# A change to a kernel

A Trainium2 kernel in raw Bass. Each change is traced through the code before it is run; then its result is given, and at the end why.

## The inputs

From the reference program:

~~~python
kernel_name = 'mk_macaron_d1_jaxref_r8_b66e17'
~~~

The reference program's inputs, by name, type and shape:

~~~text
L0_attn_x: float32 [4, 512, 128]
L0_attn_ln1_g: float32 [128]
L0_attn_ln1_b: float32 [128]
L0_attn_wq: float32 [128, 128]
L0_attn_wk: float32 [128, 128]
L0_attn_wv: float32 [128, 128]
L0_attn_wo: float32 [128, 128]
L0_attn_ln2_g: float32 [128]
L0_attn_ln2_b: float32 [128]
L0_attn_w1: float32 [128, 512]
L0_attn_w2: float32 [512, 128]
L0_ffn_router_W: float32 [128, 8]
L0_ffn_router_b: float32 [8]
L0_ffn_W1: float32 [8, 128, 512]
L0_ffn_b1: float32 [8, 512]
L0_ffn_W2: float32 [8, 512, 128]
L0_ffn_b2: float32 [8, 128]
~~~

## The kernel

This version passes the check below. Parts that the changes do not touch are left out, as marked.

~~~python
import numpy as np
import concourse.bass as bass
from concourse import mybir
from contextlib import ExitStack
P = 128
D = 128
B = 4
S = 512
TOK = B * S
T = TOK // P
GT = S // P
NG = T // GT
NE = 8
F = 512
FC = F // P
H = 16
DH = D // H
# ... lines 18 to 29 stand in the diff
QBASE = 2.0 ** 23
W1_AT, B1_AT, B2_AT, W2_AT, EW = 0, F, F + FC, F + FC + D, F + FC + D + FC * D
CW = W2_AT
def bc(ap, shape):
    return ap.broadcast_to(list(shape))
def macaron_kernel(nc, x_d, g1_d, b1_d, wq_d, wk_d, wv_d, wo_d, g2_d, b2_d, w1_d, w2_d,
                   rw_d, rb_d, ew1_d, eb1_d, ew2_d, eb2_d, out_d):
    f32, bf16, f16 = mybir.dt.float32, mybir.dt.bfloat16, mybir.dt.float16
    i16, i32, u32 = mybir.dt.int16, mybir.dt.int32, mybir.dt.uint32
    ALU, ACT, AX = mybir.AluOpType, mybir.ActivationFunctionType, mybir.AxisListType.X
    x_v = x_d.rearrange("b (t p) d -> p (b t) d", p=P)
    out_v = out_d.rearrange("b (t p) d -> p (b t) d", p=P)
    xn_scr = nc.dram_tensor("xn_scratch", [TOK, D], f32, kind="Internal").ap()
# ... lines 43 to 48 stand in the diff
            return ctx.enter_context(nc.sbuf_tensor(name, shape, dt))
        def sem(name):
            return ctx.enter_context(nc.semaphore(name))
# ... lines 52 to 54 left out
        stat = sb("stat", [P, GT, 6])
        mv = sb("mv", [P, T, 2])
# ... lines 57 to 60 left out
        wq = sb("wq", [D, D])
        wkv = sb("wkv", [D, 2 * D])
        wo = sb("wo", [D, D])
        w1 = sb("w1", [D, F])
        w2 = sb("w2", [P, FC, D])
        rw = sb("rw", [D, NE])
        rwc = sb("rwc", [D, NE])
        avg = sb("avg", [P, P])
        rb = sb("rb", [P, NE])
        gb = sb("gb", [D, 4])
# ... lines 71 to 73 left out
        ones_bf = sb("ones_bf", [P, P], bf16)
        before = sb("before", [P, P], bf16)
# ... lines 76 to 78 left out
        ltE = sb("ltE", [P, NE, NE])
        rowid = sb("rowid", [P, P], f16)
        tileid = sb("tileid", [P, NT])
# ... lines 82 to 87 stand in the diff
        ex = sb("ex", [P, T, NE])
        key = sb("key", [P, T, NE])
        kmax = sb("kmax", [P, T])
        oh = sb("oh", [P, T, NE], bf16)
        psum_e = sb("psum_e", [P, T])
        gate = sb("gate", [P, T])
# ... lines 94 to 99 left out
        eidf = sb("eidf", [P, NT])
        eid = sb("eid", [P, NT], i32)
        v3 = sb("v3", [P, T, NE])
        pos = sb("pos", [P, T])
        qf = sb("qf", [P, T])
# ... lines 105 to 111 stand in the diff
        Xg = sb("Xg", [P, UNROLL, D])
        ewc_own = sb("ewc_own", [P, UNROLL, CW])
        xT = sb("xT", [D, RING, P])
        hT = sb("hT", [P, RING, F])
        ysb = sb("ysb", [P, NT, D])
        Yg = xnT
# ... lines 118 to 136 left out
        bank = [ctx.enter_context(nc.psum_tensor(f"bank{i}", [P, 512], f32)) for i in range(8)]
        x_in = [sem(f"x_in{g}") for g in range(NG)]
        rw_in = sem("rw_in")
        eb_in = sem("eb_in")
        w_in = sem("w_in")
        ew_in = sem("ew_in")
        const_ready = sem("const_ready")
        pool_chain = sem("pool_chain")
        dve_chain = sem("dve_chain")
# ... lines 146 to 149 left out
        stats_ready = sem("stats_ready")
# ... lines 151 to 159 left out
        ex_ready = sem("ex_ready")
        oh_ready = sem("oh_ready")
# ... lines 162 to 168 stand in the diff
        dst_ready = sem("dst_ready")
        g_in = [sem(f"g_in{u}") for u in range(UNROLL)]
        ewc_in = [sem(f"ewc_in{u}") for u in range(UNROLL)]
        xg_T = sem("xg_T")
        xT_ready = sem("xT_ready")
        h_ps = sem("h_ps")
        hT_ready = sem("hT_ready")
# ... lines 176 to 181 stand in the diff
        h1_half_ready = sem("h1_half_ready")
        h1T_ps = sem("h1T_ps")
# ... lines 184 to 215 left out
        PICKS = [[(0, 2), (2, 2)], [(g, 1) for g in range(NG)]]
        def picks(m, g=NG - 1):
            return m * len(PICKS[0]) + 1 + [first + n > g for first, n in PICKS[m]].index(True)
        LN = [(kind, b) for kind in ("m0", "a", "l", "m1") for b in range(B)]
        LN_AT = {k: i + 1 for i, k in enumerate(LN)}
        def uses(ahead):
            return len(range(ahead, NT, UNROLL))
        class Tile:
# ... lines 224 to 229 stand in the diff
                eng.wait_ge(xn_by_act, before + g + 1)
            else:
                eng.wait_ge(xn_ready, m * NG - before + g + 1 - LAST_BY_ACT[m])
# ... lines 233 to 238 left out
        def _(sp):
            for g in range(NG):
                sp.dma_start(x[:, g * GT:(g + 1) * GT, :], x_v[:, g * GT:(g + 1) * GT, :]).then_inc(x_in[g], 16)
            sp.dma_start(rw[:, :], rw_d).then_inc(rw_in, 16)
            sp.dma_start(rb[:, :], rb_d.unsqueeze(0).broadcast_to([P, NE])).then_inc(rw_in, 16)
            sp.dma_start(eb1r[:, :], eb1_d.rearrange("e (c p) -> (e c) p", p=P)).then_inc(eb_in, 16)
            sp.dma_start(ew[:, :, B2_AT:W2_AT], eb2_d.unsqueeze(0).broadcast_to([P, NE, D])).then_inc(ew_in, 16)
# ... lines 246 to 282 stand in the diff
                else:
                    sp.wait_ge(out_ready, n + 1)
                sp.dma_start(out_v[:, g * GT:(g + 1) * GT, :], x[:, g * GT:(g + 1) * GT, :]).then_inc(out_done, 16)
            sp.wait_ge(out_done, 16 * NG)
        @block.gpsimd
        def _(pool):
            chain = [0]
            def link(ins):
                chain[0] += 1
                ins.then_inc(pool_chain, 1)
                pool.wait_ge(pool_chain, chain[0])
            g = nc.gpsimd
            g.memset(ident[:, :], 0.0).then_inc(pool_chain, 1)
            g.memset(ones_bf[:, :], 1.0).then_inc(pool_chain, 1)
            g.memset(bmask[:, :, :], 1.0).then_inc(pool_chain, 1)
            g.memset(hmask[:, :], 1.0).then_inc(pool_chain, 1)
# ... lines 299 to 305 stand in the diff
                            pattern=[[-1, P]], channel_multiplier=1).then_inc(const_ready, 1)
            g.iota(prefer[:, :], [[-1, NE]], base=NE, channel_multiplier=0,
                   allow_small_or_imprecise_dtypes=True).then_inc(const_ready, 1)
            g.affine_select(out=before[:, :], in_=before[:, :], compare_op=ALU.is_gt, fill=0.0, base=0,
                            pattern=[[1, P]], channel_multiplier=-1).then_inc(const_ready, 1)
            g.affine_select(out=ltE[:, :, :], in_=ltE[:, :, :], compare_op=ALU.is_gt, fill=0.0, base=0,
                            pattern=[[1, NE], [-1, NE]], channel_multiplier=0).then_inc(const_ready, 1)
            def normaliser(at):
                kind, n = LN[at]
                pool.wait_ge(stats_ready, at + 1)
                a, ts = at % 2, slice(n * GT, (n + 1) * GT)
                v = mv[:, ts, 1:2]
                g.tensor_scalar(vin[:, a, :, 0:1], v, 1.0, EPS, ALU.mult, ALU.add).then_inc(pool_chain, 1)
                chain[0] += 1
                if kind == "l" or kind == "m0" and n < LAST_BY_ACT[0] or kind == "m1" and n < LAST_BY_ACT[1]:
                    g.tensor_scalar(nmean[:, a, :, :], mv[:, ts, 0:1], -1.0, None, ALU.mult).then_inc(pool_chain, 1)
                    chain[0] += 1
                    pool.wait_ge(pool_chain, chain[0])
                    link(g.tensor_tensor(out=rstd[:, ts, 0:1], in0=vin[:, a, :, 0:1], in1=mhalf[:, :, 0:1], op=ALU.pow))
                    g.tensor_tensor(out=shift[:, ts, 0:1], in0=rstd[:, ts, 0:1], in1=nmean[:, a, :, :],
                                    op=ALU.mult).then_inc(rstd_ready, 1)
                    return
                if kind != "a":
                    pool.wait_ge(pool_chain, chain[0])
# ... lines 330 to 332 left out
                g.tensor_scalar(vin[:, a, :, 1:2], v, 1.0 + EPS, EPS * EPS, ALU.mult, ALU.add).then_inc(pool_chain, 1)
                g.tensor_scalar(nmean[:, a, :, :], mv[:, ts, 0:1], -1.0, None, ALU.mult).then_inc(pool_chain, 1)
                chain[0] += 2
                pool.wait_ge(pool_chain, chain[0])
                for f, done in ((1, rstd_ready), (0, rstd0_ready)):
                    link(g.tensor_tensor(out=rstd[:, ts, f:f + 1], in0=vin[:, a, :, f:f + 1], in1=mhalf[:, :, f:f + 1],
                                         op=ALU.pow))
                    g.tensor_tensor(out=shift[:, ts, f:f + 1], in0=rstd[:, ts, f:f + 1], in1=nmean[:, a, :, :],
                                    op=ALU.mult).then_inc(done, 1)
            pool.wait_ge(const_ready, 2)
            for at in range(NG):
                normaliser(at)
            g.iota(rowid[:, :], [[1, P]], base=0, channel_multiplier=0,
                   allow_small_or_imprecise_dtypes=True).then_inc(const_ready, 1)
            g.iota(tileid[:, :], [[1, NT]], base=0, channel_multiplier=0,
                   allow_small_or_imprecise_dtypes=True).then_inc(const_ready, 1)
            link(g.iota(token1[:, :], [[P, T]], base=1, channel_multiplier=1,
# ... lines 350 to 355 stand in the diff
                g.affine_select(out=m_, in_=m_, compare_op=ALU.is_ge, fill=0.0, base=DH - 1,
                                pattern=[[-s_, n_] for s_, n_ in pat], channel_multiplier=-1).then_inc(const_ready, 1)
            g.memset(gelu_bias[:, :], -0.1 * HALF).then_inc(const_ready, 1)
            g.memset(vx[:, :, :, D:D + 1], 1.0).then_inc(ones_ready, 1)
            def move_rows(m):
                def gather(k):
                    if k >= UNROLL:
                        pool.wait_ge(xg_T, m * NT + k - UNROLL + 1)
                    g.indirect_dma_start(out=Xg[:, k % UNROLL, :], out_offset=None, in_=xn_scr,
                                         in_offset=bass.IndirectOffsetOnAxis(ap=srcu[:, k:k + 1], axis=0)
                                         ).then_inc(g_in[k % UNROLL], 16)
                def scatter(k):
# ... lines 368 to 387 stand in the diff
                g.tensor_tensor(out=x[:, ts, :], in0=Yg[:, ts, :], in1=x[:, ts, :], op=ALU.add).then_inc(done, 1)
            def residuals(b):
                pool.wait_ge(h2_ready, b + 1)
# ... lines 391 to 400 stand in the diff
                if b + 1 < B:
                    residuals(b + 1)
                normaliser(LN_AT["m1", b] - 1)
            move_rows(1)
            combine(1, POOL_GROUP, out_by_pool)
        @block.scalar
        def _(act):
            A = nc.scalar.activation
            def take_xn(m, g):
                act.wait_ge(xnT_ps, m * NG + g + 1)
                A(xnT[:, g * GT:(g + 1) * GT, :], bank[xn_bank(m, g)][:, :], ACT.Copy).then_inc(xnT_ready, 1)
            def exponentials(m):
                act.wait_ge(lg_ready, picks(m))
                A(ex[:, :, :], lg[:, :, :], ACT.Exp).then_inc(ex_ready, 1)
            def experts(m):
                for k in range(NT):
                    t = Tile(k)
                    act.wait_ge(h_ps, m * NT + 1 + t.k)
                    for c in range(FC):
                        last = A(hT[:, t.slot, c * P:(c + 1) * P], bank[2 + t.parity][:, c * P:(c + 1) * P],
                                 ACT.Relu, bias=ewc[t.ahead][:, B1_AT + c:B1_AT + c + 1])
                    last.then_inc(hT_ready, 1)
            def renormalise(m, g):
                act.wait_ge(rstd_ready, LN_AT[f"m{m}", g])
                for t in range(g * GT, (g + 1) * GT):
                    last = A(xn[:, t, :], x[:, t, :], ACT.Identity, scale=rstd[:, t, 0:1], bias=shift[:, t, 0:1])
# ... lines 427 to 436 left out
            for g in range(LAST_BY_ACT[0]):
                store_xn(g)
            exponentials(0)
            for g in range(LAST_BY_ACT[0], NG):
                store_xn(g)
            experts(0)
            act.wait_ge(w_in, 16 * 10)
            act.wait_ge(ones_ready, 1)
            def norm1(b):
                act.wait_ge(h1T_ps, b + 1)
                A(h1T[:, b % 2, :], bank[0][:, :], ACT.Identity, scale=gb[:, 0:1], bias=gb[:, 1:2]
                  ).then_inc(h1T_ready, 1)
            def normal1(b):
                act.wait_ge(rstd_ready, LN_AT["a", b])
                for t in range(b * GT, (b + 1) * GT if b else GT // 2):
                    last = A(h1[:, b % 2, t % GT, :], x[:, t, :], ACT.Identity, scale=rstd[:, t, 1:2], bias=shift[:, t, 1:2])
                last.then_inc(h1_ready, 1)
            def attention_input(b):
                act.wait_ge(rstd0_ready, b + 1)
                for t in range(b * GT, (b + 1) * GT):
                    last = A(xi[:, t, :], x[:, t, :], ACT.Identity, scale=rstd[:, t, 0:1], bias=shift[:, t, 0:1])
                last.then_inc(xi_ready, 1)
            def take_kv(b):
                s = b % 2
                act.wait_ge(k_ps, b + 1)
                A(ek[:, s, :, :], bank[3][:, :].rearrange("p (t d) -> p t d", d=D), ACT.Exp)
                A(rk[:, s, :, :], bank[3][:, :].rearrange("p (t d) -> p t d", d=D), ACT.Relu).then_inc(k_out, 1)
                act.wait_ge(v_ps, b + 1)
                A(vx[:, s, :, 0:D], bank[4][:, :].rearrange("p (t d) -> p t d", d=D), ACT.Copy).then_inc(v_out, 1)
            def take_q(b):
# ... lines 467 to 469 left out
                A(rq[:, s, :], bank[2][:, :], ACT.Relu).then_inc(q_out, 1)
            def normal2(b):
                act.wait_ge(rstd_ready, LN_AT["l", b])
# ... lines 473 to 490 left out
            for b in range(B):
# ... lines 492 to 503 left out
                A(attT[:, b % 2, :], bank[1][:, :], ACT.Copy).then_inc(attT_ready, 1)
# ... lines 505 to 528 left out
        def _(pe):
            mm = nc.tensor.matmul
            def keep_warm(n):
                for _ in range(n):
                    mm(bank[2][:, :], ones_bf[:, :], bc(ones_bf[:, :].unsqueeze(1), [P, 4, P]), start=True, stop=True)
            pe.wait_ge(const_ready, 2)
            keep_warm(WARM_START // 2)
            def turn_xn(m, g):
# ... lines 537 to 540 left out
                if g >= 2 - m:
                    pe.wait_ge(xnT_ready, m * NG + g - 1 + m)
# ... lines 543 to 546 left out
            def logits(m, g):
                pe.wait_ge(xnT_ready, m * NG + g + 1)
# ... lines 549 to 551 left out
                at = 0 if m else g % 2 * GT
                for j in range(GT):
                    last = mm(bank[logits_bank(m, g)][:, (at + j) * NE:(at + j + 1) * NE], xnT[:, g * GT + j, :], rwc[:, :], start=True, stop=True)
                last.then_inc(logits_ps, 1)
            def ranks(m):
# ... lines 557 to 581 stand in the diff
                    pe.wait_ge(g_in[t.ahead], 16 * (m * uses(t.ahead) + 1 + t.round))
                    nc.tensor.transpose(bank[t.parity][:, 0:P], Xg[:, t.ahead, :], ident[:, :]).then_inc(xg_T, 1)
                def up(k):
# ... lines 585 to 587 left out
                    for c in range(FC):
                        last = mm(bank[2 + t.parity][:, c * P:(c + 1) * P], ewc[t.ahead][:, c * P:(c + 1) * P],
                                  xT[:, t.slot, :], start=True, stop=True)
                    last.then_inc(h_ps, 1)
                def down(k):
                    t = Tile(k)
                    pe.wait_ge(hT_ready, m * NT + 1 + t.k)
                    if k + 1 == NT:
                        pe.wait_ge(y_ready, m * NT + t.k - 1)
                    for c in range(FC):
                        last = mm(bank[4 + t.parity][:, 0:D], hT[:, t.slot, c * P:(c + 1) * P],
                                  ew[:, bass.ds(e[k], 1), W2_AT + c * D:W2_AT + (c + 1) * D].squeeze(1), start=c == 0, stop=c == FC - 1)
# ... lines 600 to 612 left out
            mm(bank[4][:, 0:NE], avg[:, :], rw[:, :], start=True, stop=True).then_inc(rwmean_ps, 1)
            for g in range(NG):
                keep_warm(2)
                if g + 2 < NG:
                    turn_xn(0, g + 2)
                logits(0, g)
            pe.wait_ge(eb_in, 16)
# ... lines 620 to 640 stand in the diff
            keep_warm(WARM_STEP // 2)
            def turn1(b):
                pe.wait_ge(h1_ready, b + 1)
# ... lines 644 to 648 left out
            def keys_values(b):
# ... lines 650 to 652 left out
                for bk, at, done in ((3, 0, k_ps), (4, D, v_ps)):
                    for j in range(GT):
                        last = mm(bank[bk][:, j * D:(j + 1) * D], h1T[:, b % 2, j * P:(j + 1) * P],
                                  wkv[:, at:at + D], start=True, stop=True)
                    last.then_inc(done, 1)
            def queries(b):
                if b >= 1:
                    pe.wait_ge(q_out, b)
                mm(bank[2][:, :], wq[:, :], h1T[:, b % 2, :], start=True, stop=True).then_inc(q_ps, 1)
# ... lines 662 to 757 left out
        def _(dve):
            chain = [0]
            v = nc.vector
            def link(ins):
                chain[0] += 1
                ins.then_inc(dve_chain, 1)
                dve.wait_ge(dve_chain, chain[0])
            def later(ins):
                chain[0] += 1
                ins.then_inc(dve_chain, 1)
                return chain[0]
            def statistics(kind, n, src):
# ... lines 770 to 774 left out
                last.then_inc(stats_ready, 1)
                dve.wait_ge(stats_ready, LN_AT[kind, n])
# ... lines 777 to 782 left out
            def pick(m, g, n=1):
                ts, nt = slice(g * GT, (g + n) * GT), n * GT
                dve.wait_ge(logits_ps, m * NG + g + n)
                dve.wait_ge(rstd_ready, LN_AT[f"m{m}", g + n - 1])
                link(v.tensor_tensor(out=lg[:, ts, :],
                                     in0=bank[logits_bank(m, g)][:, 0:nt * NE].rearrange("p (t e) -> p t e", e=NE),
                                     in1=bc(rstd[:, ts, 0:1], [P, nt, NE]), op=ALU.mult))
                link(v.tensor_tensor(out=lg[:, ts, :], in0=lg[:, ts, :],
                                     in1=bc(rb[:, :].unsqueeze(1), [P, nt, NE]), op=ALU.add))
                link(v.tensor_reduce(lmax[:, ts], lg[:, ts, :], AX, ALU.max))
                v.tensor_tensor(out=lg[:, ts, :], in0=lg[:, ts, :], in1=bc(lmax[:, ts].unsqueeze(2), [P, nt, NE]),
                                op=ALU.subtract).then_inc(lg_ready, 1)
                dve.wait_ge(lg_ready, picks(m, g))
                if m == 0 and g == 0:
                    dve.wait_ge(const_ready, 3)
                link(v.scalar_tensor_tensor(out=key[:, ts, :], in0=lg[:, ts, :], scalar=0.0,
                                            in1=bc(prefer[:, :].unsqueeze(1), [P, nt, NE]),
                                            op0=ALU.is_ge, op1=ALU.mult))
                link(v.tensor_reduce(kmax[:, ts], key[:, ts, :], AX, ALU.max))
                v.tensor_tensor(out=oh[:, ts, :], in0=key[:, ts, :], in1=bc(kmax[:, ts].unsqueeze(2), [P, nt, NE]),
                                op=ALU.is_equal).then_inc(oh_ready, 1)
            def gates(m):
                dve.wait_ge(ex_ready, m + 1)
# ... lines 806 to 817 stand in the diff
                link(v.tensor_tensor(out=cm[:, :, :], in0=bc(cnt[:, :].unsqueeze(1), [P, NE, NE]), in1=ltE[:, :, :],
                                     op=ALU.mult))
                link(v.tensor_reduce(sx[:, :], cm[:, :, :], AX, ALU.add))
                send_done = later(v.tensor_tensor(out=send[:, :], in0=sx[:, :], in1=cnt[:, :], op=ALU.add))
                v3_done = later(v.scalar_tensor_tensor(
                    out=v3[:, :, :], in0=bc(sx[:, :].unsqueeze(1), [P, T, NE]), scalar=float(P),
                    in1=R[:, 0:T * NE].rearrange("p (t e) -> p t e", e=NE), op0=ALU.mult, op1=ALU.add))
                dve.wait_ge(dve_chain, send_done)
                ek_done = later(v.tensor_tensor(out=ek_c[:, :, :], in0=bc(tileid[:, :].unsqueeze(2), [P, NT, NE]),
                                                in1=bc(send[:, :].unsqueeze(1), [P, NT, NE]), op=ALU.is_ge))
                dve.wait_ge(dve_chain, v3_done)
                v3_done = later(v.tensor_tensor(out=v3[:, :, :], in0=v3[:, :, :], in1=oh[:, :, :], op=ALU.mult))
                dve.wait_ge(dve_chain, ek_done)
                eid_done = later(v.tensor_reduce(eidf[:, :], ek_c[:, :, :], AX, ALU.add))
                dve.wait_ge(dve_chain, v3_done)
                pos_done = later(v.tensor_reduce(pos[:, :], v3[:, :, :], AX, ALU.add))
                dve.wait_ge(dve_chain, eid_done)
                v.tensor_scalar(eid[:, :], eidf[:, :], NE - 1.0, None, ALU.min).then_inc(eid_ready, 1)
                dve.wait_ge(dve_chain, pos_done)
                link(v.tensor_scalar(qf[:, :], pos[:, :], 1.0 / P, -0.498046875, ALU.mult, ALU.add))
                link(v.tensor_scalar(qf[:, :], qf[:, :], MAGIC, MAGIC, ALU.add, ALU.subtract))
                link(v.scalar_tensor_tensor(out=rf[:, :], in0=qf[:, :], scalar=-float(P), in1=pos[:, :],
# ... lines 840 to 855 stand in the diff
                    dve.wait_ge(xg_T, m * NT + 1 + t.k)
                    v.tensor_copy(xT[:, t.slot, :], bank[t.parity][:, 0:P]).then_inc(xT_ready, 1)
                def take_y(k):
                    t = Tile(k)
                    dve.wait_ge(y_ps, m * NT + 1 + t.k)
                    v.tensor_tensor(out=ysb[:, t.k, :], in0=bank[4 + t.parity][:, 0:D],
                                    in1=ewc[t.ahead][:, B2_AT:W2_AT], op=ALU.add).then_inc(y_ready, 1)
                take_x(0)
                take_x(1)
                for k in range(NT):
# ... lines 866 to 873 stand in the diff
                return last
            def begin0(g):
                dve.wait_ge(x_in[g], 16)
                statistics("m0", g, x)
            def renormalise(m, g):
                dve.wait_ge(rstd_ready, LN_AT[f"m{m}", g])
# ... lines 880 to 883 left out
            v.tensor_tensor(out=rwc[:, :], in0=rw[:, :], in1=bank[4][:, 0:NE], op=ALU.subtract).then_inc(rwc_ready, 1)
# ... lines 885 to 891 left out
            v.tensor_copy(ew[:, :, B1_AT:B2_AT], bank[7][:, 0:NE * FC].rearrange("p (e c) -> p e c", c=FC)
                          ).then_inc(ebias_ready, 1)
# ... lines 894 to 903 stand in the diff
            def phi_k(b):
                s = b % 2
# ... lines 906 to 909 left out
                dve.wait_ge(q_out, b + 1)
                phi(phiq[:, s, :], eq[:, s, :], rq[:, s, :], phiq_ready)
# ... lines 912 to 918 stand in the diff
                v.tensor_scalar(KVm[:, s, D:D + H], hmask[:, :], bank[5][:, D:D + 1], None, ALU.mult
                                ).then_inc(KVm_ready, 1)
            def divide(b):
# ... lines 922 to 924 left out
                for j in range(2):
                    last = v.tensor_scalar(den[:, s, 2 * j:2 * j + 2, :], nd[j][:, :, D:D + H], 1e-6, None, ALU.add)
                link(last)
                link(v.reciprocal(rden[:, s, :, :], den[:, s, :, :]))
                for j in range(2):
                    ts = slice(2 * j, 2 * j + 2)
                    last = v.tensor_tensor(
                        out=att[:, s, ts, :].rearrange("p t (h e) -> p t h e", e=DH),
                        in0=nd[j][:, :, 0:D].rearrange("p t (h e) -> p t h e", e=DH),
                        in1=bc(rden[:, s, ts, :].unsqueeze(3), [P, 2, H, DH]), op=ALU.mult)
# ... lines 935 to 957 left out
            dve.wait_ge(rstd_ready, LN_AT["a", 0])
# ... lines 959 to 980 left out
            for b in range(B):
# ... lines 982 to 987 left out
                v.tensor_tensor(out=x[:, b * GT:(b + 1) * GT, :],
                                in0=bank[6 + b % 2][:, :].rearrange("p (t d) -> p t d", d=D),
                                in1=xi[:, b * GT:(b + 1) * GT, :], op=ALU.add).then_inc(x3_ready, 1)
# ... lines 991 to 997 left out
            for g in range(NG):
                if g != POOL_GROUP:
                    combine(1, g).then_inc(out_ready, 1)
# ... lines 1001 to 1022 left out
~~~

## The check

Each version is built for the chip and then run in the instruction-level simulator with its race detector on. The run must end, and the outputs must be finite and agree with the reference within bounds. A version can fail by a data race, a semaphore race, a deadlock, NaN or inf, wrong values, a read of memory that it has not written, or a refusal by the build. The simulator fills memory that was never written with NaN and refuses most reads of bytes that still belong to an earlier tile.

## Change 1, to the kernel above

~~~diff
--- before.py
+++ after.py
@@ -18,12 +18,19 @@
 LEVELS = 256
 HALF = LEVELS // 2
 NT = (TOK + NE * (P - 1)) // P
+HALVES = 2
+HT = T // HALVES
+HGT = NG // HALVES
+NV = HALVES * NE
+TPE = TOK // P
+EARLY = (TOK // HALVES + NE * (P - 1)) // P
 UNROLL = 8
 RING = 4
 FIRST = 2
 AHEAD = UNROLL + 2
 LAST_BY_ACT = (2, 3)
 POOL_GROUP = 1
+BEGIN0 = NT - 3
 WARM_START, WARM_FRONT, WARM_ROUTE, WARM_GATHER, WARM_STEP, WARM_TAIL = 14, 6, 16, 14, 6, 10
 EPS = 1e-5
 MAGIC = 1.5 * 2.0 ** 23
@@ -43,6 +50,8 @@
     y_scr = nc.dram_tensor("y_scratch", [TOK + NT * P, D], f32, kind="Internal").ap()
     xn_scr_v = xn_scr.rearrange("(t p) d -> p t d", p=P)
     y_scr_v = y_scr[0:TOK, :].rearrange("(t p) d -> p t d", p=P)
+    slot_scr = nc.dram_tensor("slot_scratch", [NT * P, D], f32, kind="Internal").ap()
+    slot_scr_v = slot_scr.rearrange("(k p) d -> p k d", p=P)
     ctx = ExitStack()
     with ctx:
         def sb(name, shape, dt=f32):
@@ -82,6 +91,11 @@
         token1 = sb("token1", [P, T])
         padrow = sb("padrow", [P, NT])
         mhalf = sb("mhalf", [P, GT, 2])
+        ecap = sb("ecap", [P, NE])
+        sel_end = sb("sel_end", [NV, HALVES, NE])
+        sel_step = sb("sel_step", [NV, NV])
+        add_step = sb("add_step", [NV, 2])
+        ones_v = sb("ones_v", [NV, P])
         xnT = sb("xnT", [D, T, P])
         lg = sb("lg", [P, T, NE])
         lmax = sb("lmax", [P, T])
@@ -105,7 +119,14 @@
         rf = sb("rf", [P, T])
         empty = sb("empty", [P, NT])
         inq = sb("inq", [P, T, NT], f16)
-        inqt = sb("inqt", [P, T, NT], f16)
+        csb = sb("csb", [P, NV])
+        tcol = sb("tcol", [NV, 1])
+        steps = sb("steps", [NV, 2])
+        inv = sb("inv", [NV, NT])
+        code = sb("code", [P, NT])
+        kq = sb("kq", [P, T, NT])
+        ktok = sb("ktok", [P, T])
+        posu = sb("posu", [P, T], u32)
         inr = sb("inr", [P, T, P], f16)
         srcu = sb("srcu", [P, NT], u32)
         dstu = sb("dstu", [P, NT], u32)
@@ -162,7 +183,14 @@
         rank_ps = sem("rank_ps")
         eid_ready = sem("eid_ready")
         inq_ready = sem("inq_ready")
-        inqt_ready = sem("inqt_ready")
+        csb_ready = sem("csb_ready")
+        counts_ps = sem("counts_ps")
+        tcol_ready = sem("tcol_ready")
+        steps_ps = sem("steps_ps")
+        inv_ready = sem("inv_ready")
+        code_ps = sem("code_ps")
+        code_ready = sem("code_ready")
+        posu_ready = sem("posu_ready")
         inr_ready = sem("inr_ready")
         src_ps = sem("src_ps")
         src_ready = sem("src_ready")
@@ -176,6 +204,9 @@
         y_ps = sem("y_ps")
         y_ready = sem("y_ready")
         y_scattered = sem("y_scattered")
+        y_stored = [sem(f"y_stored{h}") for h in range(HALVES)]
+        w2_in = sem("w2_in")
+        yb_in = [sem(f"yb_in{g}") for g in range(NG)]
         yg_in = [sem(f"yg_in{g}") for g in range(NG)]
         combined = sem("combined")
         h1_ready = sem("h1_ready")
@@ -224,6 +255,8 @@
             def __init__(self, k):
                 self.k, self.parity, self.slot = k, k % 2, k % RING
                 self.ahead, self.round = k % UNROLL, k // UNROLL
+        def load_list(eng, table, most):
+            return nc.values_load_multi_w_load_instructions(table[0:1, 0:NT], [eng.engine], min_val=0, max_val=most)[1]
         def wait_xn(eng, m, g):
             before = sum(LAST_BY_ACT[:m])
             if g < LAST_BY_ACT[m]:
@@ -246,37 +279,45 @@
             sp.dma_start(ew[:, :, W1_AT:W1_AT + F], ew1_d.rearrange("e p f -> p e f")).then_inc(ew_in, 16)
             for e in range(NE):
                 sp.dma_start(ew[:, e, W2_AT:EW].rearrange("p (c d) -> p c d", d=D),
-                             ew2_d[e, :, :].rearrange("(c p) d -> p c d", p=P)).then_inc(ew_in, 16)
-            for dst, src in ((wq[:, :], wq_d), (wkv[:, 0:D], wk_d), (wkv[:, D:2 * D], wv_d), (wo[:, :], wo_d),
-                             (w1[:, :], w1_d), (w2[:, :, :], w2_d.rearrange("(c p) d -> p c d", p=P))):
-                sp.dma_start(dst, src).then_inc(w_in, 16)
-            for j, v in enumerate((g1_d, b1_d, g2_d, b2_d)):
-                sp.dma_start(gb[:, j:j + 1], v.rearrange("(d a) -> d a", a=1)).then_inc(w_in, 16)
+                             ew2_d[e, :, :].rearrange("(c p) d -> p c d", p=P)).then_inc(w2_in, 16)
+            attention_weights = [(wq[:, :], wq_d), (wkv[:, 0:D], wk_d), (wkv[:, D:2 * D], wv_d), (wo[:, :], wo_d),
+                             (w1[:, :], w1_d), (w2[:, :, :], w2_d.rearrange("(c p) d -> p c d", p=P))]
+            attention_weights += [(gb[:, j:j + 1], v.rearrange("(d a) -> d a", a=1))
+                                  for j, v in enumerate((g1_d, b1_d, g2_d, b2_d))]
             for m in range(2):
                 for g in range(NG if m else 0):
                     wait_xn(sp, m, g)
                     sp.dma_start(xn_scr_v[:, g * GT:(g + 1) * GT, :],
                                  xn[:, g * GT:(g + 1) * GT, :]).then_inc(xn_stored, 16)
-                def expert(t):
-                    return sp.value_load(eid[0:1, t.k:t.k + 1], min_val=0, max_val=NE - 1)
                 def load_weights(t, e):
                     sp.dma_start(ewc[t.ahead], ew[:, bass.ds(e, 1), 0:CW].squeeze(1)).then_inc(ewc_in[t.ahead], 16)
+                def store_slots(k):
+                    sp.dma_start(slot_scr_v[:, k, :], ysb[:, k, :]).then_inc(y_stored[k >= EARLY], 16)
                 sp.wait_ge(eid_ready, m + 1)
+                experts = load_list(sp, eid, NE - 1)
                 if m == 0:
-                    sp.wait_ge(ew_in, 16 * (2 + NE))
+                    sp.wait_ge(ew_in, 16 * 2)
                     sp.wait_ge(ebias_ready, 1)
                 for k in range(NT):
                     t = Tile(k)
-                    e = expert(t)
                     if k == FIRST:
                         sp.wait_ge(src_ready, m + 1)
                     if k >= UNROLL:
                         sp.wait_ge(y_ready, m * NT + 1 + k - UNROLL)
-                    load_weights(t, e)
-                sp.wait_ge(y_scattered, 16 * NT * (m + 1))
-                for g in range(NG):
-                    sp.dma_start(Yg[:, g * GT:(g + 1) * GT, :],
-                                 y_scr_v[:, g * GT:(g + 1) * GT, :]).then_inc(yg_in[g], 16)
+                        if m == 0:
+                            store_slots(k - UNROLL)
+                    load_weights(t, experts[k])
+                    if m == 0 and 0 <= k - UNROLL < len(attention_weights):
+                        sp.dma_start(*attention_weights[k - UNROLL]).then_inc(w_in, 16)
+                if m == 0:
+                    for k in range(NT - UNROLL, NT):
+                        sp.wait_ge(y_ready, 1 + k)
+                        store_slots(k)
+                else:
+                    sp.wait_ge(y_scattered, 16 * NT)
+                    for g in range(NG):
+                        sp.dma_start(Yg[:, g * GT:(g + 1) * GT, :],
+                                     y_scr_v[:, g * GT:(g + 1) * GT, :]).then_inc(yg_in[g], 16)
             for n, g in enumerate([g for g in range(NG) if g != POOL_GROUP] + [POOL_GROUP]):
                 if g == POOL_GROUP:
                     sp.wait_ge(out_by_pool, 1)
@@ -299,7 +340,12 @@
             g.memset(ltE[:, :, :], 1.0).then_inc(pool_chain, 1)
             g.memset(before[:, :], 1.0).then_inc(pool_chain, 1)
             g.memset(avg[:, :], 1.0 / D).then_inc(pool_chain, 1)
-            chain[0] += 7
+            g.memset(sel_end[:, :, :], 1.0).then_inc(pool_chain, 1)
+            g.memset(sel_step[:, :], 0.0).then_inc(pool_chain, 1)
+            g.memset(add_step[:, 0:1], 0.0).then_inc(pool_chain, 1)
+            g.memset(add_step[:, 1:2], float(TPE)).then_inc(pool_chain, 1)
+            g.memset(ones_v[:, :], 1.0).then_inc(pool_chain, 1)
+            chain[0] += 12
             g.memset(mhalf[:, :, :], -0.5).then_inc(const_ready, 1)
             pool.wait_ge(pool_chain, chain[0])
             g.affine_select(out=ident[:, :], in_=ident[:, :], compare_op=ALU.not_equal, fill=1.0, base=0,
@@ -350,6 +396,19 @@
                    allow_small_or_imprecise_dtypes=True))
             g.iota(padrow[:, :], [[P, NT]], base=TOK + 1, channel_multiplier=1,
                    allow_small_or_imprecise_dtypes=True).then_inc(const_ready, 1)
+            g.iota(ecap[:, :], [[TOK, NE]], base=0, channel_multiplier=0,
+                   allow_small_or_imprecise_dtypes=True).then_inc(const_ready, 1)
+            link(g.affine_select(out=sel_end[:, :, :], in_=sel_end[:, :, :], compare_op=ALU.is_ge, fill=0.0, base=0,
+                                 pattern=[[NE, HALVES], [1, NE]], channel_multiplier=-1))
+            g.affine_select(out=sel_end[:, :, :], in_=sel_end[:, :, :], compare_op=ALU.is_gt, fill=0.0, base=NV,
+                            pattern=[[-NV, HALVES], [-1, NE]], channel_multiplier=1).then_inc(const_ready, 1)
+            link(g.affine_select(out=sel_step[:, :], in_=sel_step[:, :], compare_op=ALU.not_equal, fill=-1.0, base=0,
+                                 pattern=[[-1, NV]], channel_multiplier=1))
+            g.affine_select(out=sel_step[:, :], in_=sel_step[:, :], compare_op=ALU.not_equal, fill=1.0, base=NE - 1,
+                            pattern=[[-1, NV]], channel_multiplier=1).then_inc(const_ready, 1)
+            g.affine_select(out=add_step[:, 1:2], in_=add_step[:, 1:2], compare_op=ALU.not_equal,
+                            fill=-float(TPE * (NE - 1)), base=-(NE - 1), pattern=[[0, 1]], channel_multiplier=1
+                            ).then_inc(const_ready, 1)
             for m_, pat in ((bmask[:, :, :], [[-DH, H], [0, DH]]), (hmask[:, :], [[-DH, H]])):
                 link(g.affine_select(out=m_, in_=m_, compare_op=ALU.is_ge, fill=0.0, base=0,
                                      pattern=pat, channel_multiplier=1))
@@ -368,20 +427,32 @@
                     pool.wait_ge(y_ready, m * NT + k + 1)
                     g.indirect_dma_start(out=y_scr, out_offset=bass.IndirectOffsetOnAxis(ap=dstu[:, k:k + 1], axis=0),
                                          in_=ysb[:, k, :], in_offset=None).then_inc(y_scattered, 16)
-                pool.wait_ge(inq_ready, m + 1)
-                g.tensor_tensor(out=inqt[:, :, :], in0=inq[:, :, :], in1=bc(token1[:, :].unsqueeze(2), [P, T, NT]),
-                                op=ALU.mult).then_inc(inqt_ready, 1)
+                if m == 0:
+                    pool.wait_ge(code_ready, 1)
+                    link(g.tensor_scalar(eidf[:, :], code[:, :], 1.0 / TPE, 0.5 / TPE - 0.5, ALU.mult, ALU.add))
+                    link(g.tensor_scalar(eidf[:, :], eidf[:, :], MAGIC, MAGIC, ALU.add, ALU.subtract))
+                    g.tensor_scalar(eid[:, :], eidf[:, :], NE - 1.0, None, ALU.min).then_inc(eid_ready, 1)
                 pool.wait_ge(xn_stored, 16 * NG * (m + 1))
                 pool.wait_ge(src_ready, m + 1)
+                if m == 0:
+                    for k in range(NT):
+                        gather(k)
+                    return
                 for k in range(AHEAD):
                     gather(k)
-                pool.wait_ge(dst_ready, m + 1)
+                pool.wait_ge(dst_ready, 1)
                 for k in range(NT):
                     scatter(k)
                     if k + AHEAD < NT:
                         gather(k + AHEAD)
+            def bring_back(group):
+                here = slot_scr[0:(EARLY if group < HGT else NT) * P, :]
+                for t in range(group * GT, (group + 1) * GT):
+                    g.indirect_dma_start(out=Yg[:, t, :], out_offset=None, in_=here,
+                                         in_offset=bass.IndirectOffsetOnAxis(ap=posu[:, t:t + 1], axis=0)
+                                         ).then_inc(yb_in[group], 16)
             def combine(m, group, done):
-                pool.wait_ge(yg_in[group], 16 * (m + 1))
+                pool.wait_ge(yg_in[group] if m else yb_in[group], 16 if m else 16 * GT)
                 ts = slice(group * GT, (group + 1) * GT)
                 link(g.tensor_tensor(out=Yg[:, ts, :], in0=Yg[:, ts, :], in1=bc(gate[:, ts].unsqueeze(2), [P, GT, D]),
                                      op=ALU.mult))
@@ -391,10 +462,17 @@
                 g.tensor_tensor(out=xi[:, b * GT:(b + 1) * GT, :], in0=xi[:, b * GT:(b + 1) * GT, :],
                                 in1=x[:, b * GT:(b + 1) * GT, :], op=ALU.add).then_inc(res_ready, 1)
             move_rows(0)
+            pool.wait_ge(posu_ready, 1)
+            pool.wait_ge(y_stored[0], 16 * EARLY)
+            for group in range(HGT):
+                bring_back(group)
             for at in range(NG, NG + 2 * B):
-                if at == NG + 2:
-                    combine(0, 2, combined)
-                    combine(0, 3, combined)
+                if at == NG + HGT:
+                    pool.wait_ge(y_stored[1], 16 * (NT - EARLY))
+                    for group in range(HGT, NG):
+                        bring_back(group)
+                    for group in range(HGT, NG):
+                        combine(0, group, combined)
                 normaliser(at)
             residuals(0)
             for b in range(B):
@@ -557,25 +635,36 @@
                 R = bank[3]
                 pe.wait_ge(oh_ready, picks(m))
                 pe.wait_ge(const_ready, 4)
+                def blocks(t):
+                    return T - t + (t < HT)
                 def spread(t):
-                    n = T - t
-                    return bc(oh[:, t, :].unsqueeze(1), [P, n, NE])
-                mm(R[:, NE:(T + 1) * NE], ones_bf[:, :], spread(0), start=True, stop=False, skip_group_check=True)
+                    return bc(oh[:, t, :].unsqueeze(1), [P, blocks(t), NE])
+                mm(R[:, NE:(1 + blocks(0)) * NE], ones_bf[:, :], spread(0), start=True, stop=False, skip_group_check=True)
                 mm(R[:, 0:NE], before[:, :], oh[:, 0, :], start=False, stop=False, skip_group_check=True)
                 mm(R[:, NE:T * NE], before[:, :], oh[:, 1:T, :], start=False, stop=False, skip_group_check=True)
                 for t in range(1, T):
-                    last = mm(R[:, (t + 1) * NE:(T + 1) * NE], ones_bf[:, :], spread(t),
+                    last = mm(R[:, (t + 1) * NE:(t + 1 + blocks(t)) * NE], ones_bf[:, :], spread(t),
                               start=False, stop=t == T - 1, skip_group_check=True)
                 last.then_inc(rank_ps, 1)
+            def tile_list():
+                pe.wait_ge(csb_ready, 2)
+                mm(bank[5][0:NV, 0:1], csb[:, :], avg[:, 0:1], start=True, stop=True).then_inc(counts_ps, 1)
+                keep_warm(1)
+                pe.wait_ge(tcol_ready, 1)
+                mm(bank[5][0:NV, 2:3], sel_end[:, :, :].rearrange("v h e -> v (h e)"), tcol[:, :], start=True, stop=True)
+                mm(bank[5][0:NV, 3:4], sel_step[:, :], tcol[:, :], start=True, stop=True).then_inc(steps_ps, 1)
+                keep_warm(2)
+                pe.wait_ge(inv_ready, 1)
+                mm(bank[6][:, 0:NT], ones_v[0:NV - 1, :], inv[0:NV - 1, :], start=True, stop=True).then_inc(code_ps, 1)
             def sources(m):
-                pe.wait_ge(inqt_ready, m + 1)
+                pe.wait_ge(inq_ready, m + 1)
                 for t in range(T):
                     pe.wait_ge(inr_ready, m * T + t + 1)
-                    last = mm(bank[4][:, 0:NT], inr[:, t, :], inqt[:, t, :], start=t == 0, stop=t == T - 1)
+                    last = mm(bank[4][:, 0:NT], inr[:, t, :], inq[:, t, :], start=t == 0, stop=t == T - 1)
                 last.then_inc(src_ps, 1)
             def load_experts(m):
                 pe.wait_ge(eid_ready, m + 1)
-                return [pe.value_load(eid[0:1, k:k + 1], min_val=0, max_val=NE - 1) for k in range(NT)]
+                return load_list(pe, eid, NE - 1)
             def experts(m, e):
                 def turn(k):
                     t = Tile(k)
@@ -620,21 +709,16 @@
             nc.tensor.transpose(bank[7][:, 0:NE * FC], eb1r[:, :], ident[0:NE * FC, 0:NE * FC]).then_inc(eb1_T, 1)
             keep_warm(8)
             ranks(0)
-            keep_warm(WARM_ROUTE)
+            keep_warm(2)
+            tile_list()
+            keep_warm(WARM_ROUTE // 2)
             sources(0)
             e = load_experts(0)
             keep_warm(WARM_GATHER // 2)
+            pe.wait_ge(w2_in, 16 * NE)
             experts(0, e)
             pe.wait_ge(w_in, 16 * 10)
-            keep_warm(WARM_STEP)
-            pe.wait_ge(y_ready, NT)
-            keep_warm(WARM_STEP)
-            pe.wait_ge(y_scattered, 16 * NT)
-            keep_warm(WARM_STEP)
-            pe.wait_ge(yg_in[0], 16)
-            keep_warm(WARM_STEP)
-            pe.wait_ge(yg_in[NG - 1], 16)
-            keep_warm(WARM_STEP)
+            keep_warm(WARM_STEP // 2)
             pe.wait_ge(stats_ready, LN_AT["a", 0])
             keep_warm(WARM_STEP)
             pe.wait_ge(rstd_ready, LN_AT["a", 0])
@@ -806,12 +890,59 @@
                 link(v.tensor_reduce(psum_e[:, :], ex[:, :, :], AX, ALU.add))
                 link(v.reciprocal(gate[:, :], psum_e[:, :]))
                 link(v.tensor_scalar(gate[:, :], gate[:, :], 0.5, None, ALU.mult))
+            def row_hits(tiles):
+                for t in tiles:
+                    v.tensor_scalar(inr[:, t, :], rowid[:, :], rf[:, t:t + 1], token1[:, t:t + 1],
+                                    ALU.is_equal, ALU.mult).then_inc(inr_ready, 1)
+            def list_sources(m):
+                dve.wait_ge(src_ps, m + 1)
+                v.tensor_scalar(srcu[:, :], bank[4][:, 0:NT], 1.0, 0.0, ALU.subtract, ALU.max).then_inc(src_ready, 1)
+            def route0(R):
+                v.tensor_copy(csb[:, 0:NE], R[:, (T + 1) * NE:(T + 2) * NE]).then_inc(csb_ready, 1)
+                v.tensor_copy(csb[:, NE:NV], R[:, T * NE:(T + 1) * NE]).then_inc(csb_ready, 1)
+                link(v.tensor_tensor(out=v3[:, :, :], in0=R[:, 0:T * NE].rearrange("p (t e) -> p t e", e=NE),
+                                     in1=bc(ecap[:, :].unsqueeze(1), [P, T, NE]), op=ALU.add))
+                v3_done = later(v.tensor_tensor(out=v3[:, :, :], in0=v3[:, :, :], in1=oh[:, :, :], op=ALU.mult))
+                dve.wait_ge(counts_ps, 1)
+                link(v.tensor_scalar(tcol[:, :], bank[5][0:NV, 0:1], 1.0 / P, (P - 1.0) / P - 0.498046875,
+                                     ALU.mult, ALU.add))
+                v.tensor_scalar(tcol[:, :], tcol[:, :], MAGIC, MAGIC, ALU.add, ALU.subtract).then_inc(tcol_ready, 1)
+                dve.wait_ge(dve_chain, v3_done)
+                link(v.tensor_reduce(pos[:, :], v3[:, :, :], AX, ALU.add))
+                link(v.tensor_scalar(qf[:, :], pos[:, :], 1.0 / P, -0.498046875, ALU.mult, ALU.add))
+                dve.wait_ge(steps_ps, 1)
+                steps_done = later(v.tensor_tensor(out=steps[:, :], in0=bank[5][0:NV, 2:4], in1=add_step[:, :], op=ALU.add))
+                qf_done = later(v.tensor_scalar(qf[:, :], qf[:, :], MAGIC, MAGIC, ALU.add, ALU.subtract))
+                dve.wait_ge(dve_chain, steps_done)
+                v.tensor_scalar(inv[:, :], tileid[0:NV, :], steps[:, 0:1], steps[:, 1:2], ALU.is_ge, ALU.mult
+                                ).then_inc(inv_ready, 1)
+                dve.wait_ge(dve_chain, qf_done)
+                link(v.scalar_tensor_tensor(out=rf[:, :], in0=qf[:, :], scalar=-float(P), in1=pos[:, :],
+                                            op0=ALU.mult, op1=ALU.add))
+                row_hits(range(2))
+                dve.wait_ge(code_ps, 1)
+                v.tensor_tensor(out=code[:, :], in0=bank[6][:, 0:NT], in1=tileid[:, :], op=ALU.add
+                                ).then_inc(code_ready, 1)
+                dve.wait_ge(code_ready, 1)
+                v.tensor_tensor(out=inq[:, :, :], in0=bc(code[:, :].unsqueeze(1), [P, T, NT]),
+                                in1=bc(qf[:, :].unsqueeze(2), [P, T, NT]), op=ALU.is_equal).then_inc(inq_ready, 1)
+                row_hits(range(2, T))
+                list_sources(0)
+                link(v.tensor_tensor(out=kq[:, :, :], in0=inq[:, :, :], in1=bc(tileid[:, :].unsqueeze(1), [P, T, NT]),
+                                     op=ALU.mult))
+                link(v.tensor_reduce(ktok[:, :], kq[:, :, :], AX, ALU.add))
+                v.scalar_tensor_tensor(out=posu[:, :], in0=ktok[:, :], scalar=float(P), in1=rf[:, :],
+                                       op0=ALU.mult, op1=ALU.add).then_inc(posu_ready, 1)
+                gates(0)
             def route(m):
                 dve.wait_ge(oh_ready, picks(m))
                 dve.wait_ge(rank_ps, m + 1)
                 if m == 0:
-                    dve.wait_ge(const_ready, 8)
+                    dve.wait_ge(const_ready, 12)
                 R = bank[3]
+                if m == 0:
+                    route0(R)
+                    return
                 link(v.tensor_scalar(ncnt[:, :], R[:, T * NE:(T + 1) * NE], 1.0 / P, (P - 1.0) / P - 0.498046875,
                                      ALU.mult, ALU.add))
                 link(v.tensor_scalar(cnt[:, :], ncnt[:, :], MAGIC, MAGIC, ALU.add, ALU.subtract))
@@ -840,16 +971,13 @@
                                             op0=ALU.mult, op1=ALU.add))
                 v.tensor_tensor(out=inq[:, :, :], in0=bc(tileid[:, :].unsqueeze(1), [P, T, NT]),
                                 in1=bc(qf[:, :].unsqueeze(2), [P, T, NT]), op=ALU.is_equal).then_inc(inq_ready, 1)
-                for t in range(T):
-                    v.tensor_scalar(inr[:, t, :], rowid[:, :], rf[:, t:t + 1], None, ALU.is_equal).then_inc(inr_ready, 1)
-                dve.wait_ge(src_ps, m + 1)
-                M = bank[4][:, 0:NT]
-                v.tensor_scalar(srcu[:, :], M, 1.0, 0.0, ALU.subtract, ALU.max).then_inc(src_ready, 1)
-                link(v.scalar_tensor_tensor(out=empty[:, :], in0=M, scalar=0.0, in1=padrow[:, :],
+                row_hits(range(T))
+                list_sources(1)
+                link(v.scalar_tensor_tensor(out=empty[:, :], in0=bank[4][:, 0:NT], scalar=0.0, in1=padrow[:, :],
                                             op0=ALU.is_equal, op1=ALU.mult))
-                v.scalar_tensor_tensor(out=dstu[:, :], in0=M, scalar=1.0, in1=empty[:, :],
+                v.scalar_tensor_tensor(out=dstu[:, :], in0=bank[4][:, 0:NT], scalar=1.0, in1=empty[:, :],
                                        op0=ALU.subtract, op1=ALU.add).then_inc(dst_ready, 1)
-                gates(m)
+                gates(1)
             def experts(m):
                 def take_x(k):
                     t = Tile(k)
@@ -866,8 +994,25 @@
                     if k + 2 < NT:
                         take_x(k + 2)
                     take_y(k)
+                    if m == 0 and k >= BEGIN0:
+                        begin_first(k - BEGIN0)
+            combine_done = {}
+            def begin_first(j):
+                if j == 0:
+                    dve.wait_ge(yb_in[0], 16 * GT)
+                if j < GT:
+                    combine_done[j] = later(v.scalar_tensor_tensor(out=x[:, j, :], in0=Yg[:, j, :], scalar=gate[:, j:j + 1],
+                                                                   in1=x[:, j, :], op0=ALU.mult, op1=ALU.add))
+                if j >= 1:
+                    dve.wait_ge(dve_chain, combine_done[j - 1])
+                    stat_done = later(v.bn_stats(stat[:, j - 1, :], x[:, j - 1, :]))
+                if j == GT:
+                    dve.wait_ge(dve_chain, stat_done)
+                    for t in range(GT):
+                        last = v.bn_aggr(mv[:, t, :], stat[:, t, :])
+                    last.then_inc(stats_ready, 1)
             def combine(m, g):
-                dve.wait_ge(yg_in[g], 16 * (m + 1))
+                dve.wait_ge(yg_in[g] if m else yb_in[g], 16 if m else 16 * GT)
                 for t in range(g * GT, (g + 1) * GT):
                     last = v.scalar_tensor_tensor(out=x[:, t, :], in0=Yg[:, t, :], scalar=gate[:, t:t + 1],
                                                   in1=x[:, t, :], op0=ALU.mult, op1=ALU.add)
@@ -894,10 +1039,15 @@
             route(0)
             experts(0)
             def begin(b):
-                if b < 2:
+                if b == 0:
+                    for j in range(NT - BEGIN0, GT + 1):
+                        begin_first(j)
+                    dve.wait_ge(stats_ready, LN_AT["a", 0])
+                    return
+                if b < HGT:
                     link(combine(0, b))
                 else:
-                    dve.wait_ge(combined, b - 1)
+                    dve.wait_ge(combined, b - HGT + 1)
                 statistics("a", b, x)
             def phi(dst, e, r, done):
                 v.scalar_tensor_tensor(out=dst, in0=e, scalar=1.0, in1=r, op0=ALU.min, op1=ALU.add).then_inc(done, 1)
@@ -912,7 +1062,7 @@
             def mask_kv(b):
                 s = b % 2
                 if b == 0:
-                    dve.wait_ge(const_ready, 11)
+                    dve.wait_ge(const_ready, 15)
                 dve.wait_ge(kvsum_ps, b + 1)
                 v.tensor_tensor(out=KVm[:, s, 0:D], in0=bank[5][:, 0:D], in1=bmask[:, :, :].rearrange("p h e -> p (h e)"),
                                 op=ALU.mult)
~~~

### Trace

1. The hunks, in order.
- Constants: HALVES=2, HT=8, HGT=2, NV=16, TPE=16, EARLY=2040//128=15, BEGIN0=NT-3=20 (NT=3064//128=23).
- DRAM `slot_scr`; SBUF `ecap`, `sel_end`, `sel_step`, `add_step`, `ones_v`, `csb` … `posu` added; `inqt` dropped.
- Semaphores: csb/counts/tcol/steps/inv/code/posu, `y_stored[2]`, `w2_in`, `yb_in[4]` added.
- `load_list` replaces single value loads.
- SP: W2 on `w2_in`, attention weights inside the tile loop, slot stores for m=0, Yg loads for m=1 only.
- Pool: five memsets, new selects, m=0 `eid`, gathers without scatters, `bring_back`.
- PE: extra R block, `tile_list` on banks 5 and 6, `sources` on `inq`.
- DVE: `route0`, weighted `row_hits`, `begin_first`, const_ready 12 and 15.

2. Constant counts. The Pool memsets on `pool_chain` before the wait are ident, ones_bf, bmask, hmask, ltE, before, avg, which is 7, plus five new: `chain[0] += 12` agrees. The `const_ready` order is mhalf 1, ident 2, prefer 3, before 4, ltE 5, rowid 6, tileid 7, padrow 8, ecap 9, sel_end 10, sel_step 11, add_step 12, bmask 13, hmask 14, gelu_bias 15. DVE waits for 12 in `route` and 15 in `mask_kv`, which match. token1 is linked before padrow. Each second in-place select follows a `link`. The printed lines show no ACT wait for gelu_bias, but ACT waits `ones_ready`, incremented by the Pool memset after it.

3. Ranks. Does the extra block hold the first-half count? `blocks(t)` is 17 for t=0, so columns 8:144. For t=7 it is 10, blocks 8 to 17; for t=8 it is 8, blocks 9 to 16; for t=15 it is 1, block 16. Block 16 is the total and block 17 sums t<8. 144 columns fit one bank. Only the first matmul has start=True; the later write to 0:8 finds clear bits and overwrites, as the Trainium skill's page on PSUM states. `csb` takes block T+1 first, then block T, as intended.

4. Tile list arithmetic. `csb`ᵀ·(1/128) over 128 equal rows gives each count. `tcol`: count 0 gives 0.494→0, 1 gives 0.502→1, 128 gives 1.494→1; a ceiling. `sel_end` keeps p ≤ 8h+e, then p > 16h+e-16. For h=0 this sums first-half tiles to e. For h=1 it keeps p=e+1..8+e: first-half tiles after e plus total tiles to e, which is the end of that late segment.
`sel_step` has -1 at p=j and +1 at p=j-7. For j<7 the jump is 16-len. For j=7 it is -112+c1[0]-c1[7], and `add_step` gives -112 at p=7. For j=8+e it is 16+c1[e+1]-tot[e], which equals 16 plus the change of first tile minus the segment length. Row 15 is left out by `NV - 1`, so trailing tiles carry on in expert 7 beyond its last used tile, and match no token.

5. Expert and position. Pool: code 15 gives 0.469→0, 16 gives 0.531→1, and `min 7` catches trailing codes. `pos` = 2048e+rank, and `qf`=16e+rank//128, so `inq` has one hit per token. `posu`=128·tile+`rf`, with `rf` in 0..127. First-half tokens lie in tiles below the sum of c1 tiles, at most 15=EARLY, so `slot_scr[0:EARLY * P]` is enough for groups 0 and 1. `inr` is f16 and holds at most 2048, exactly representable; the product with 0/1 `inq` gives token+1.

6. PSUM in `tile_list`. Can PE write bank 5 while DVE reads it? DVE's `tcol` read is linked, the second operation increments `tcol_ready`, and PE waits for it before columns 2 and 3. The second start=True clears bits, not column 2's data. Experts write bank 5 only after `inq_ready`, which follows DVE's `steps` read. Bank 6 is read before `code_ready`. R in bank 3 is read by the v3 link before `inq_ready`, ahead of `up(1)`. Logits reads ended by `oh_ready, picks(m)` in `ranks`. No collision.

7. DVE hazards in `route0`. The Trainium skill's VectorE page says a same-engine read after write needs a semaphore. `tcol` in place: linked. `pos`: waits v3_done. `inv` reads `steps` as pointer scalars: waits steps_done. `rf` waits qf_done; `row_hits` follows its link. `inq` waits `code_ready`. `posu` follows linked `ktok`. Both `rf` and `token1` are fp32, so the two pointer scalars share a dtype. Every edge is waited.

8. SP. `ew_in` now gets eb2 and ew1, 32, which is what SP waits for; `load_weights` copies 0:CW, ending at W2_AT, so W2 is not needed there. PE waits `w2_in, 16 * NE` before `down` reads W2. Attention loads run at k=8..17, ten of them, matching `w_in` 160. `store_slots(k-8)` follows `y_ready` k-7: k=8 stores 0, k=22 stores 14, and the tail stores 15..22 after 16..23. `y_stored` totals are 15 and 8 DMAs, waited at 240 and 128, full totals on each.

9. Is there a cycle through `begin_first`? At k=20 DVE has given 21 `y_ready` and waits `yb_in[0]` 64. That needs Pool past its gathers: gather(22) needs xg_T 15, met. It needs posu_ready, given before experts, and slot 14, which SP stores at y_ready 15, met. SP's loop to k=22 needs nothing later. Thus DVE proceeds; j=0,1,2 at k=20..22, then j=3,4 in `begin(0)`. Tile j-1's statistics wait for its combine; the aggregate waits for stat 3, after the earlier statistics on the in-order chain. `stats_ready` rises once to 5=LN_AT["a",0].

10. Later Pool order. normaliser(4) and (5) need a0 and a1, whose Yg groups 0 and 1 are already issued. At 6 Pool waits the second store semaphore, gathers groups 2 and 3, and combines. DVE `begin(2)` waits combined 1 and `begin(3)` 2. No wait runs backwards.

11. Reuse of buffers. Yg is xnT: PE's logits reads end before `oh_ready`, on which routing and the slot stores depend. `gate` is written before experts(0), and Yg can arrive only after `y_ready`. ysb's m=1 rewrite comes after `combined`, which follows both `y_stored` waits. eid for m=1 is written by DVE after the whole first block, so the second eid_ready increment cannot meet the first wait. In m=1, scatter alone counts on `y_scattered`, 16·23, and `yg_in` is 16, matching the waits.

12. Removed waits and unknowns. PE's dropped waits on `y_scattered` and `yg_in` only paced warmup; keep_warm writes bank 2, whose last reader finished before `down(22)`. Aliases in lines 118–136 are left out, so whether an attention buffer lies over ysb cannot be told. The signature of `values_load_multi_w_load_instructions` and the register count on SP are also unseen. Net SBUF growth is about 1.8 KB; the total cannot be formed.

13. Weighing. The routing algebra, semaphore counts, and bank order all close. The riskiest new access is `bring_back` reading `slot_scr` early, closed by `pool.wait_ge(y_stored[0], 16 * EARLY)` with the first half bounded by 15 tiles. Residual doubt lies in hidden aliases and the load helper. The forecast is a pass.

Verdict before the run: it passes the check (chance of passing: 80 in 100).

### Result

The version passed the check. It also gave the right result on a Trainium2 chip.

## Why change 1 passed

A near version failed with a data race:

~~~text
PsumBankConflict: PSUM bank conflict (core 0): Activation READ(bank3) and the earlier DVE READ(bank3) both use PSUM bank 3, partitions 0-31, and nothing orders them: the earlier instruction is DVE instruction #57 and engine Activation is only synchronized with DVE instructions through #55.
Prior Instruction I-5062 : DVE TensorTensor wait:S[const_ready]>=12 out=[dt.float32@v3_set:[[128, 128], [1, 128]]] in=[dt.float32@bank3_set:[[512, 128], [1, 128]], dt.float32@ecap_set:[[8, 128], [0, 16], [1, 8]]] op=AluOpType.add  update:S[dve_chain]++1
[cut]
~~~

From that version to this one (the hunks that bear on the fault; 8 others are left out):

~~~diff
--- before.py
+++ after.py
@@ -452,6 +447,7 @@
                         gather(k + AHEAD)
             def bring_back(group):
+                here = slot_scr[0:(EARLY if group < HGT else NT) * P, :]
                 for t in range(group * GT, (group + 1) * GT):
-                    g.indirect_dma_start(out=Yg[:, t, :], out_offset=None, in_=slot_scr,
+                    g.indirect_dma_start(out=Yg[:, t, :], out_offset=None, in_=here,
                                          in_offset=bass.IndirectOffsetOnAxis(ap=posu[:, t:t + 1], axis=0)
                                          ).then_inc(yb_in[group], 16)
@@ -522,7 +518,4 @@
             for g in range(LAST_BY_ACT[0], NG):
                 store_xn(g)
-            act.wait_ge(rank_ps, 1)
-            A(csb[:, 0:NE], bank[3][:, (T + 1) * NE:(T + 2) * NE], ACT.Copy)
-            A(csb[:, NE:NV], bank[3][:, T * NE:(T + 1) * NE], ACT.Copy).then_inc(csb_ready, 1)
             experts(0)
             act.wait_ge(w_in, 16 * 10)
@@ -655,5 +648,5 @@
                 last.then_inc(rank_ps, 1)
             def tile_list():
-                pe.wait_ge(csb_ready, 1)
+                pe.wait_ge(csb_ready, 2)
                 mm(bank[5][0:NV, 0:1], csb[:, :], avg[:, 0:1], start=True, stop=True).then_inc(counts_ps, 1)
                 keep_warm(1)
~~~

The easiest place to break was the new pair of reads that copy the counts out of `bank[3]` into `csb`. In the near version those copies were Activation instructions, `A(csb[:, 0:NE], bank[3][...], ACT.Copy)`, held only by `act.wait_ge(rank_ps, 1)`. DVE waits for the same `rank_ps` and then reads bank 3 in the `v3` add with `ecap`.

The message names that pair: `Activation READ(bank3)` against a DVE TensorTensor reading bank 3 and `ecap`, on partitions 0-31, with "nothing orders them". Both wait for PE; neither waits for the other. The rule comes from the message and agrees with the Trainium skill's page on PSUM: two engines on one bank and quadrant collide even when both only read and the columns differ.

In this version `route0` does both copies itself, `v.tensor_copy(csb[:, 0:NE], R[...]).then_inc(csb_ready, 1)` and its partner, so every reader of bank 3 there is on the in-order DVE queue. PE waits `csb_ready, 2`, so both halves are in `csb` before the count matmul. Bank 3 is next written by expert `up(1)`, after `inq_ready`, which follows the linked `v3` read.

The trace in hindsight. The forecast was right. Steps 3 and 6 carry the bank argument, but step 6 lists only the `v3` link as the reader of R; the two `csb` copies also read bank 3, are the accesses the near version got wrong, and were not weighed. Step 13 ranks `bring_back` as the riskiest access instead. Step 7's "Every edge is waited" passes over the two copies as well; they are covered through `csb_ready, 2` and queue order. The counts recompute: NT 23, EARLY 15, `const_ready` 12 and 15, stores 15 and 8, weights 160. The result settles the doubts left in step 12 about aliases, the load helper and space.

To carry over. When a change adds a read of a PSUM bank, list every engine that touches that bank and quadrant after the same producer, reads included, and keep them on one engine or order them by a semaphore.
